# A change to a kernel

A Trainium2 kernel in raw Bass. Each change is traced through the code before it is run; then its result is given, and at the end why.

## The inputs

From the reference program:

~~~python
kernel_name = 'mk_adj_resnorm_d4_adj_r2_0cf339'
~~~

The reference program's inputs, by name, type and shape:

~~~text
x: float32 [32, 256, 128]
adj: float32 [256, 256]
L0_gnn_W1: float32 [256, 128]
L0_gnn_b1: float32 [256]
L0_gnn_g1: float32 [256]
L0_gnn_be1: float32 [256]
L0_gnn_W2: float32 [128, 256]
L0_gnn_b2: float32 [128]
L0_gnn_g2: float32 [128]
L0_gnn_be2: float32 [128]
L1_gnn_W_lin: float32 [128, 128]
L1_gnn_W_val: float32 [128, 128]
L1_gnn_a: float32 [4, 32]
L1_gnn_W_out: float32 [128, 128]
L1_gnn_src: int32 [256]
L1_gnn_dst: int32 [256]
L2_gnn_W1: float32 [128, 256]
L2_gnn_W2: float32 [256, 512]
L2_gnn_W3: float32 [512, 128]
L3_gnn_W: float32 [128, 128]
L3_gnn_a: float32 [256, 1]
~~~

## The kernel

This version passes the check below. Parts that the changes do not touch are left out, as marked.

~~~python
from contextlib import ExitStack
import concourse.bass as bass
from concourse import mybir
F32 = mybir.dt.float32
F32R = mybir.dt.float32r
I32 = mybir.dt.int32
ALU = mybir.AluOpType
ACT = mybir.ActivationFunctionType
AX_X = mybir.AxisListType.X
P = 128
B, N, D = 32, 256, 128
T = N // P
E = 256
ET = E // P
# ... lines 15 to 18 left out
GA, GB = H2A // P, H2B // P
Q = B // 2
IT = Q // 2
W = 2 * N
# ... lines 23 to 27 left out
def build(nc, x, adj, adj_t, w1_t, w2_t, bn_cols, wv_t, wq_t, a_head, wo_t, src,
          dst, edge_cols, l2w1, l2w2, l2w3, l3w, l3a, l3w_t, out):
    ctx = ExitStack()
    with ctx:
        def sb(name, shape, dt=F32, scope=ctx):
            return scope.enter_context(nc.sbuf_tensor(name, shape, dt))
        def sem(name):
            return ctx.enter_context(nc.semaphore(name))
        def hilo(name, shape, scope=ctx):
            return sb(name + "_hi", shape, F32R, scope), sb(name + "_lo", shape, F32R, scope)
        psum = ctx.enter_context(nc.psum_tensor("psum", [P, 8, 512], F32))
        def bank(k, n=1):
            return psum[:, k:k + n, :]
        def gathered_bank(s):
            return bank(2 + 2 * s, 2)
        def in_turn(*makers):
            made = []
            for k, make in enumerate(makers):
                scope = ctx if k == len(makers) - 1 else ExitStack()
# ... lines 47 to 50 left out
        ident = sb("ident", [P, P])
        ones = sb("ones", [P, P])
        iota_row = sb("iota_row", [P, N])
        iota_col = sb("iota_col", [P, T])
        adjs, wv_lo = in_turn(lambda c: sb("adjs", [P, 2, T, N], scope=c), lambda c: sb("wv_lo", [P, 2, ET, 2, D], F32R, c))
        adj_sb, adjt_sb = adjs[:, 0], adjs[:, 1]
        a_hat, wv_hi = in_turn(lambda c: hilo("a_hat", [P, T, N], c), lambda c: sb("wv_hi", [P, 2, ET, 2, D], F32R, c))
        wgt = hilo("wgt", [P, T, N])
        mask = sb("mask", [P, T, N])
        w1_raw, attn_t = in_turn(lambda c: sb("w1_raw", [P, H0], scope=c), lambda c: sb("attn_t", [P, ET, P], scope=c))
        x3_hi, (w1t, w2t, wvq) = in_turn(
            lambda c: sb("x3_hi", [P, 2, T, 2, D], F32R, c),
            lambda c: (hilo("w1t", [P, H0], c), sb("w2t", [P, H0 // P, D], scope=c), sb("wvq", [P, 2, D], scope=c)))
        wot = sb("wot", [P, D])
        head_a = sb("head_a", [P, HEADS])
        l2w1_raw, esb = in_turn(lambda c: sb("l2w1_raw", [P, H2A], scope=c), lambda c: sb("esb", [P, 2, ET, P // 2], scope=c))
        l2w1_s = hilo("l2w1_s", [P, H2A])
        l2w2_raw = sb("l2w2_raw", [P, GA, H2B])
        l2w2_s = hilo("l2w2_s", [P, GA, H2B])
        l2w3_s = sb("l2w3_s", [P, GB, D])
        l3w_s = sb("l3w_s", [P, D])
        l3wt_s = sb("l3wt_s", [P, D])
# ... lines 73 to 75 left out
        ext_lo, (sel, reset, same) = in_turn(
            lambda c: sb("ext_lo", [P, 2, 2, 2, N], F32R, c),
            lambda c: (sb("sel", [P, T, 2, E], F32R, c),
                       sb("reset", [P, 2, E], scope=c), sb("same", [P, 2, E], scope=c)))
        sel_src_t = sb("sel_src_t", [P, ET, N], F32R)
        log_a = sb("log_a", [P, E])
        scope_x = ExitStack()
        x0 = hilo("x0", [P, 2, T, 2, D], scope_x)
        scope_x.close()
# ... lines 85 to 95 stand in the diff
        picked, a_edge_done, log_ready = sem("picked"), sem("a_edge_done"), sem("log_ready")
        weights_split, wgt_ready = sem("weights_split"), sem("wgt_ready")
        bst1 = sb("bst1", [P, H0 // P, Q, 6])
        bst2 = sb("bst2", [P, Q, 6])
        bagg = sb("bagg", [P, 3, 2])
        bco = sb("bco", [P, 4, 3])
        scope_o = ExitStack()
# ... lines 103 to 109 stand in the diff
        h_stat, bn1_ready = sem("h_stat"), sem("bn1_ready")
        relu_ready, o_done, o_out = sem("relu_ready"), sem("o_done"), sem("o_out")
        o_stat, bn2_ready = sem("o_stat"), sem("bn2_ready")
        bn_chain, bn_var, bn_root, bn_eps = sem("bn_chain"), sem("bn_var"), sem("bn_root"), sem("bn_eps")
        def wait_apart(eng, own, signal, value):
            if not isinstance(value, int):
# ... lines 116 to 121 left out
        class LayerNorm:
            def __init__(self, tag, late):
# ... lines 124 to 132 left out
                self.root = sem(f"ln{tag}_root")
                self.one_stats, self.one_mean, self.one_var, self.one_root, self.one_rstd = (
                    (sem(f"ln{tag}_one_{k}") for k in ("stats", "mean", "var", "root", "rstd")) if late else [None] * 5)
# ... lines 136 to 149 left out
        def ln_var_eps(dve, p, ln):
# ... lines 151 to 153 left out
            dve.tensor_scalar(ln.v[:].rearrange("p s k -> p (s k)"), ln.ag[:].rearrange("p s k c -> p (s k) c")[:, :, 1],
                              LN_EPS, None, ALU.add).then_inc(ln.var, 1)
        def ln_power(pool, p, ln):
            pool.wait_ge(ln.var, p + 1 - ln.late)
            pool.tensor_tensor(ln.r[:].rearrange("p s k -> p (s k)"), ln.v[:].rearrange("p s k -> p (s k)"), mhalf[:],
                               ALU.pow).then_inc(ln.root, 1)
            pool.wait_ge(ln.root, p + 1 - ln.late)
            pool.tensor_tensor(ln.b[:].rearrange("p s k -> p (s k)"), ln.m[:].rearrange("p s k -> p (s k)"),
                               ln.r[:].rearrange("p s k -> p (s k)"), ALU.mult).then_inc(ln.rstd, 1)
# ... lines 163 to 167 left out
        def first_moments(dve, q, ln, shared):
# ... lines 169 to 179 left out
            dve.tensor_scalar(ln.v[:, s], ln.ag[:, s, :, 1], LN_EPS, None, ALU.add).then_inc(ln.one_var, 1)
        def first_power(pool, q, ln, shared):
# ... lines 182 to 184 left out
            if shared:
                pool.wait_ge(ln.one_root, q + 1)
                pool.tensor_tensor(ln.b[:, s], ln.m[:, s], ln.r[:, s], ALU.mult).then_inc(ln.one_rstd, 1)
# ... lines 188 to 194 left out
        def first_scale(act, q, ln, ks, done):
            s = q % 2
            act.wait_ge(ln.one_rstd, q + 1)
            for k in ks:
                y = xn[:, q, k // 2, k % 2, :]
                i = act.activation(y, y, ACT.Identity, bias=ln.b[:, s, k:k + 1], scale=ln.r[:, s, k:k + 1])
            i.then_inc(done, 1)
        def ln_root(act, p, ln):
            act.wait_ge(ln.mean, p + 1)
            act.activation(ln.v[:].rearrange("p s k -> p (s k)"), ln.ag[:].rearrange("p s k c -> p (s k) c")[:, :, 1],
                           ACT.Sqrt, bias=eps[:]).then_inc(ln.var, 1)
# ... lines 206 to 208 left out
        def ln_apply(dve, y, dst_of, p, s, ln):
            dve.wait_ge(ln.rstd, p + 1 - ln.late)
            for k in range(4):
                i = dve.tensor_scalar(dst_of(k // 2, k % 2), y(s, k // 2, k % 2), ln.ag[:, s, k, 0:1],
                                      ln.r[:, s, k:k + 1], ALU.subtract, ALU.mult)
            i.then_inc(ln.done, 1)
        def ln_scale(act, y, p, s, ln):
            act.wait_ge(ln.rstd, p + 1 - ln.late)
            for k in range(4):
                i = act.activation(y(s, k // 2, k % 2), y(s, k // 2, k % 2), ACT.Identity, bias=ln.b[:, s, k:k + 1],
                                   scale=ln.r[:, s, k:k + 1])
            i.then_inc(ln.done, 1)
        def three(pe, o, lhs, rhs, start, stop):
            pe.matmul(o, lhs[0], rhs[0], start=start, stop=False)
            pe.matmul(o, lhs[0], rhs[1], start=False, stop=False)
            return pe.matmul(o, lhs[1], rhs[0], start=False, stop=stop)
        bnt_ready, t1_done = sem("bnt_ready"), sem("t1_done")
        x1_hi, x1_lo = sem("x1_hi"), sem("x1_lo")
        x1_half_hi, x1_half_lo = sem("x1_half_hi"), sem("x1_half_lo")
# ... lines 228 to 234 stand in the diff
        xs_hi, xs_lo = sem("xs_hi"), sem("xs_lo")
        pt_done, pt_hi, pt_lo = sem("pt_done"), sem("pt_hi"), sem("pt_lo")
        h1_done, h1_hi, h1_lo = sem("h1_done"), sem("h1_hi"), sem("h1_lo")
        qt_done, qt_hi, qt_lo = sem("qt_done"), sem("qt_hi"), sem("qt_lo")
# ... lines 239 to 249 left out
        def row(p):
            return lambda s, t, j: xn[:, 2 * p + s, t, j, :]
        def last_sum(s, t, j):
            return ob[:, s, t, j, :]
        x_nat = x.rearrange("b (t n) d -> n t b d", n=P)
        out_nat = out.rearrange("b (t n) d -> n t b d", n=P)
        aggt, pt, s3 = in_turn(lambda c: hilo("aggt", [P, 2, W], c),
                               lambda c: hilo("pt", [P, 2, W], c), lambda c: hilo("s3", [P, 2, T, 2, D], c))
        x3_lo, l1 = in_turn(lambda c: sb("x3_lo", [P, 2, T, 2, D], F32R, c), lambda c: sb("l1", [P, 2, W], scope=c))
        setup1 = ExitStack()
        edge_i = sb("edge_i", [P, 2, E], I32, scope=setup1)
        edge_f = sb("edge_f", [P, 2, E], scope=setup1)
        key_row = sb("key_row", [P, E], scope=setup1)
        less = sb("less", [P, ET, E], scope=setup1)
        ecol_bc = sb("ecol_bc", [P, 2, ET, P], scope=setup1)
# ... lines 265 to 270 stand in the diff
        ext_hi = sb("ext_hi", [P, 2, 2, 2, N], F32R, late1)
        axt = sb("axt", [P, 2, W], scope=late1)
        late1.close()
        bnt = sb("bnt", [P, 2, W])
# ... lines 275 to 277 left out
        perm = sb("perm", [P, ET, E], scope=setup2)
        sorted_bc = sb("sorted_bc", [P, 2, E], scope=setup2)
        ssrc = sb("ssrc", [P, T, E], scope=setup2)
        sdst = sb("sdst", [P, T, E], scope=setup2)
        prod = sb("prod", [P, T, E], scope=setup2)
        diff = sb("diff", [P, 2, E], scope=setup2)
        sq = sb("sq", [P, T, N], scope=setup2)
        adj_dst = sb("adj_dst", [P, T, E], scope=setup2)
# ... lines 286 to 289 left out
        ecol_i = sb("ecol_i", [P, 2, ET], I32)
# ... lines 291 to 294 left out
        dinv = sb("dinv", [P, T])
        root = sb("root", [P, T])
        soft = sb("soft", [P, 2, 4, N])
# ... lines 298 to 304 left out
        hraw = sb("hraw", [P, H0 // P, Q, W], scope=scope0)
        scope0.close()
        vall = sb("vall", [P, ET, B, D])
        scope3 = ExitStack()
        g1 = sb("g1", [P, 2, 2, 2, E], scope=scope3)
        scope3.close()
        qt = hilo("qt", [P, 2, GA, W])
        h1, h2 = in_turn(lambda c: hilo("h1", [P, 2, 2, T, H2A], c), lambda c: sb("h2", [P, 2, GB, W], scope=c))
        SMALL = 4
        HALF = P // 2
        SM_STEPS, SM_EXP, SM_RESULT = 10, 5, 9
# ... lines 316 to 346 stand in the diff
                    for t in range(T):
                        sp.dma_start(out_nat[:, t, bass.ds(4 * p + 2 * s, 2), :], ob[:, s, t, :, :]).then_inc(stored[s], 16)
            def store_half(p, s, j):
                q = 2 * p + s
                sp.dma_start(out_nat[:, :, 2 * q + j, :], xn[:, q, :, j, :]).then_inc(stored[s], 16)
            for j in range(2):
                sp.wait_ge(ln1.done, 2 * IT + j + 1)
                store_half(IT - 1, 0, j)
            for s in range(2):
                sp.wait_ge(ln3.done, 2 * (IT - 2) + s + 1)
                for j in range(2):
                    store_half(IT - 2, s, j)
            for j in range(2):
                sp.wait_ge(ln1.done, 2 * IT + 2 + j + 1)
                store_half(IT - 1, 1, j)
            for s in range(2):
                sp.wait_ge(stored[s], 32 * IT)
        @block.gpsimd
        def _(pool):
            steps = [0]
            def link(ins):
                steps[0] += 1
                ins.then_inc(pc, 1)
# ... lines 370 to 379 stand in the diff
            pool.iota(iota_col[:], pattern=[[P, T]], base=0, channel_multiplier=1,
# ... lines 381 to 394 stand in the diff
            pool.tensor_scalar(key_row[:], edge_f[:, 0, :], float(E), None, ALU.mult)
            link(pool.tensor_scalar(key_col[:], ecol_f[:, 0, :], float(E), None, ALU.mult))
            pool.tensor_tensor(key_row[:], key_row[:], iota_row[:, 0:E], ALU.add)
            link(pool.tensor_tensor(key_col[:], key_col[:], iota_col[:, 0:ET], ALU.add))
# ... lines 399 to 404 stand in the diff
            for k in range(2):
                for t in range(ET):
                    i = pool.tensor_scalar(ecol_bc[:, k, t, :], ones[:], ecol_f[:, k, t:t + 1], None, ALU.mult)
            i.then_inc(edges_ranked, 1)
            pool.wait_ge(s_wts, 16 * 12)
            pairs = ((l2w1_s, l2w1_raw[:]), (l2w2_s, l2w2_raw[:]))
            for hl, raw in pairs:
                i = pool.tensor_copy(hl[0][:], raw)
            link(i)
# ... lines 414 to 420 stand in the diff
            pool.tensor_tensor(wgt[1][:], sq[:], wgt[0][:], ALU.subtract).then_inc(wgt_ready, 1)
            pool.wait_ge(sorted_out, 1)
            for t in range(T):
# ... lines 424 to 427 left out
            link(pool.memset(diff[:], 1.0))
            pool.tensor_tensor(sel[:, :, 0, :], ssrc[:], sdst[:], ALU.add)
            pool.tensor_copy(sel[:, :, 1, :], sdst[:]).then_inc(sel_ready, 1)
            pool.tensor_tensor(diff[:, 0, 1:E], sorted_bc[:, 0, 1:E], sorted_bc[:, 0, 0:E - 1], ALU.subtract)
            link(pool.tensor_tensor(diff[:, 1, 0:E - 1], sorted_bc[:, 0, 1:E], sorted_bc[:, 0, 0:E - 1], ALU.subtract))
            link(pool.tensor_scalar(same[:], diff[:], 0.0, None, ALU.is_equal))
            pool.tensor_scalar(reset[:], same[:], 1.0, BIG, ALU.subtract, ALU.mult)
# ... lines 435 to 438 left out
            pool.tensor_tensor(prod[:], adj_dst[:], ssrc[:], ALU.mult).then_inc(picked, 1)
            def split_x1(p, s, first):
# ... lines 441 to 445 left out
                pool.tensor_copy(x1s[0][:, s], xn[:, q]).then_inc(x1_hi, 1)
                wait_apart(pool, pz, x1_hi, q + 1)
                pool.tensor_tensor(x1s[1][:, s], xn[:, q], x1s[0][:, s], ALU.subtract).then_inc(x1_lo, 1)
# ... lines 449 to 470 left out
            def split_x(p, s, first):
# ... lines 472 to 476 left out
                pool.tensor_copy(xs[0][:, s], xn[:, q]).then_inc(xs_hi, 1)
                wait_apart(pool, pz, xs_hi, q + 1)
                pool.tensor_tensor(xs[1][:, s], xn[:, q], xs[0][:, s], ALU.subtract).then_inc(xs_lo, 1)
            def split_x3(p, first):
                for s in range(2):
# ... lines 482 to 485 left out
                    pool.tensor_copy(x3_hi[:, s], xn[:, q]).then_inc(x3_hi_ok, 1)
                    wait_apart(pool, pz, x3_hi_ok, q + 1)
                    pool.tensor_tensor(x3_lo[:, s], xn[:, q], x3_hi[:, s], ALU.subtract).then_inc(x3_lo_ok, 1)
# ... lines 489 to 503 left out
            pool.wait_ge(ve_out, Q // 2)
# ... lines 505 to 514 left out
            pool.wait_ge(ve_out, Q)
            pool.wait_ge(sm, 2 * SM_STEPS)
            with pool.Fori(2, IT - 2) as p:
# ... lines 518 to 523 left out
            def sixth_shift(s):
                pool.wait_ge(ln0.rstd, IT - 3 + 2 + s + 1)
                pool.tensor_tensor(ln0.b[:, s], ln0.m[:, s], ln0.r[:, s], ALU.mult).then_inc(ln0.root, 1)
# ... lines 527 to 539 left out
        @block.vector
        def _(dve):
            steps = [0]
            def link(ins):
# ... lines 544 to 569 stand in the diff
            def h_stats(q):
                wait_apart(dve, dc, h_out, q + 1)
                for k in range(H0 // P):
                    i = dve.bn_stats(bst1[:, k, q, :], hraw[:, k, q, :])
                i.then_inc(h_stat, 1)
            def last_stats(q, s):
                dve.wait_ge(h_done, q + 1)
                for k in range(H0 // P):
                    i = dve.bn_stats(bst1[:, k, q, :], bank(2 + 2 * s + k)[:, 0, :])
                i.then_inc(h_stat, 1)
# ... lines 580 to 604 stand in the diff
            for s in range(2):
                last_stats(Q - 2 + s, s)
            dve.wait_ge(h_stat, Q)
            cs = [0]
# ... lines 609 to 612 left out
            def coefficients(ks, stats, bias, gamma, beta, turn):
                mean, rstd, scale, shift = (bco[:, c, ks] for c in range(4))
                for n, k in enumerate(range(ks.start, ks.stop)):
# ... lines 616 to 618 left out
                if turn == 2:
                    dve.tensor_scalar(bagg[:, ks, 1], bagg[:, ks, 1], BN_EPS, None, ALU.add).then_inc(bn_eps, 1)
                bn_link(dve.tensor_tensor(mean, bagg[:, ks, 0], bias, ALU.add))
                if turn == 2:
                    dve.tensor_copy(oraw[:, Q - 1, :], bank(1)[:, 0, :]).then_inc(o_out, 1)
                bn_link(dve.tensor_tensor(shift, bias, mean, ALU.subtract))
# ... lines 625 to 627 left out
                bn_link(dve.tensor_tensor(scale, rstd, gamma, ALU.mult))
                bn_link(dve.tensor_tensor(shift, shift, scale, ALU.mult))
                return dve.tensor_tensor(shift, shift, beta, ALU.add)
            coefficients(slice(0, 2), [bst1[:, k].rearrange("p q c -> p (q c)") for k in range(2)],
# ... lines 632 to 639 left out
            with dve.Fori(0, IT - 1) as p:
# ... lines 641 to 646 left out
            dve.wait_ge(o_stat, Q)
            coefficients(slice(2, 3), [bst2[:].rearrange("p q c -> p (q c)")],
# ... lines 649 to 653 left out
                ln_var_eps(dve, p, ln)
            def apply(p, ln):
                for s in range(2):
                    ln_apply(dve, row(p), lambda t, j: row(p)(s, t, j), p, s, ln)
# ... lines 658 to 664 stand in the diff
                for s in range(2):
                    sum0_slot(p, s)
            def leaky_slot(p, s):
                dve.wait_ge(z_ready, 2 * p + s + 1)
                dve.scalar_tensor_tensor(out=l1[:, s, :], in0=z1[:, s, :], scalar=SLOPE, in1=z1[:, s, :],
                                         op0=ALU.mult, op1=ALU.max).then_inc(l_ready, 1)
# ... lines 671 to 679 left out
            def apply0(p):
                dve.wait_ge(ln0.rstd, p + 1 - ln0.late)
                for k in range(4):
                    y = row(p)(0, k // 2, k % 2)
                    i = dve.tensor_scalar(y, y, ln0.ag[:, 0, k, 0:1], ln0.r[:, 0, k:k + 1], ALU.subtract, ALU.mult)
                i.then_inc(ln0_done[0], 2)
            dve.wait_ge(o_done, Q)
# ... lines 687 to 692 left out
            rev = slice(None, None, -1)
            def take_scores(half):
                dve.wait_ge(e_done, (half + 1) * Q // 2)
# ... lines 696 to 720 left out
            def x1_high_low(q, j):
                dve.wait_ge(x1_hi if j else x1_half_hi, q + 1)
                dve.tensor_tensor(x1s[1][:, q, :, j, :], xn[:, q, :, j, :], x1s[0][:, q, :, j, :],
                                  ALU.subtract).then_inc(x1_lo if j else x1_half_lo, 1)
            def x1_low(q):
                dve.wait_ge(x1_hi, q + 1)
                dve.tensor_tensor(x1s[1][:, q % 2], xn[:, q], x1s[0][:, q % 2], ALU.subtract).then_inc(x1_lo, 1)
# ... lines 728 to 777 left out
            def add(p, s, done, psum_bank, ln):
                q = 2 * p + s
                dve.wait_ge(done, q + 1)
                dve.tensor_tensor(xn[:, q], bank(psum_bank)[:, 0, :].rearrange("p (t j d) -> p t j d", t=T, j=2), xn[:, q],
                                  ALU.add).then_inc(ln.added, 1)
            def weighted_low(p, s):
                dve.wait_ge(wv_hi_ok, 2 * p + s + 1)
                dve.tensor_tensor(wv_lo[:, s], wv[:, s], wv_hi[:, s], ALU.subtract).then_inc(wv_lo_ok, 1)
# ... lines 786 to 791 left out
            def xs_low(q):
                dve.wait_ge(xs_hi, q + 1)
                dve.tensor_tensor(xs[1][:, q], xn[:, q], xs[0][:, q], ALU.subtract).then_inc(xs_lo, 1)
# ... lines 795 to 808 left out
            def pt_low(p, s):
                dve.wait_ge(pt_hi, 2 * p + s + 1)
                dve.tensor_tensor(pt[1][:, s, :], bank(4 + s)[:, 0, :], pt[0][:, s, :], ALU.subtract).then_inc(pt_lo, 1)
            def h1_low(p, s):
                dve.wait_ge(h1_hi, 2 * p + s + 1)
                dve.scalar_tensor_tensor(out=h1[1][:, s].rearrange("p j t f -> p (j t f)"),
                                         in0=bank(2 * s, 2).rearrange("p k c -> p (k c)"), scalar=0.0,
                                         in1=h1[0][:, s].rearrange("p j t f -> p (j t f)"),
                                         op0=ALU.max, op1=ALU.subtract).then_inc(h1_lo, 1)
            def qt_low(p, s):
                dve.wait_ge(qt_hi, 2 * p + s + 1)
                dve.tensor_tensor(qt[1][:, s], bank(2 * s, 2), qt[0][:, s], ALU.subtract).then_inc(qt_lo, 1)
            def s3_low(p, s):
                dve.wait_ge(s3_hi, 2 * p + s + 1)
                dve.tensor_tensor(s3[1][:, s], bank(s)[:, 0, :].rearrange("p (t j d) -> p t j d", t=T, j=2),
                                  s3[0][:, s], ALU.subtract).then_inc(s3_lo, 1)
# ... lines 825 to 841 left out
            def highest(p):
                dve.wait_ge(tm_done, 2 * p + 2)
                dve.wait_ge(s12_ok, 2 * p + 2)
                dve.tensor_tensor(zm[:, 0], m3[:], s12[:, :, 0, :], ALU.add).then_inc(m_step, 1)
                dve.wait_ge(m_step, 3 * p + 1)
                dve.scalar_tensor_tensor(out=zm[:, 1], in0=zm[:, 0], scalar=SLOPE, in1=zm[:, 0],
                                         op0=ALU.mult, op1=ALU.max).then_inc(m_step, 1)
                dve.wait_ge(m_step, 3 * p + 2)
                dve.tensor_scalar(zm[:, 2], zm[:, 1], -1.0, None, ALU.mult).then_inc(m_step, 1)
            def leaky3(p, s):
                dve.wait_ge(zt_ready, 2 * p + s + 1)
                z = soft[:, s].rearrange("p k n -> p (k n)")
                dve.scalar_tensor_tensor(out=z, in0=z, scalar=SLOPE, in1=z, op0=ALU.mult, op1=ALU.max).then_inc(lk_ready, 1)
            def turned_low(p, slots=(0, 1)):
                for s in slots:
                    dve.wait_ge(ext_hi_ok, 2 * p + s + 1)
                    dve.tensor_tensor(ext_lo[:, s].rearrange("p j t n -> p (j t n)"),
                                      bank(2 * s, 2).rearrange("p k c -> p (k c)"),
                                      ext_hi[:, s].rearrange("p j t n -> p (j t n)"), ALU.subtract).then_inc(ext_lo_ok, 1)
# ... lines 861 to 936 left out
            def slot_scores(p, s, c, ok):
                for k in range(4):
                    to = soft[:, s, k, 0:D] if c else wv[:, s, k // 2, k % 2, :]
# ... lines 940 to 942 left out
            def end_norm_stats(n):
# ... lines 944 to 959 left out
                dve.tensor_scalar(ln0.v[:, s], ln0.ag[:, s, :, 1], LN_EPS, None, ALU.add).then_inc(ln0.var, 1)
# ... lines 961 to 978 left out
            def end_maxima(s):
                dve.wait_ge(s2_done, 2 * L + s + 1)
                for k in L3_ORDER:
                    dve.tensor_tensor_reduce(out=soft[:, s, k, :], in0=bank(s)[:, 0, (k % 2) * N:(k % 2 + 1) * N],
                                             in1=mask[:, k // 2, :], scale=1.0, scalar=-2 * BIG, op0=ALU.add,
                                             op1=ALU.max, accum_out=m3[:, s, k:k + 1]).then_inc(tm_done, 1)
            def end_highest(s):
                dve.wait_ge(tm_done, 2 * L + 4 * s + 4)
                dve.wait_ge(own_ok, 2 + s + 1)
                dve.tensor_tensor(zm[:, 0, s], m3[:, s], s12[:, s, 0, :], ALU.add).then_inc(m_step, 1)
                dve.wait_ge(m_step, 3 * L + 3 * s + 1)
                dve.scalar_tensor_tensor(out=zm[:, 1, s], in0=zm[:, 0, s], scalar=SLOPE, in1=zm[:, 0, s],
                                         op0=ALU.mult, op1=ALU.max).then_inc(m_step, 1)
                dve.wait_ge(m_step, 3 * L + 3 * s + 2)
                dve.tensor_scalar(zm[:, 2, s], zm[:, 1, s], -1.0, None, ALU.mult).then_inc(m_step, 1)
            def end_leaky(s):
                for n, k in enumerate(L3_ORDER):
                    dve.wait_ge(zt_ready, 2 * L + 4 * s + n + 1)
                    z = soft[:, s, k, :]
                    dve.scalar_tensor_tensor(out=z, in0=z, scalar=SLOPE, in1=z, op0=ALU.mult, op1=ALU.max).then_inc(lk_ready, 1)
# ... lines 999 to 1007 left out
            def fin_norm_stats(s, j):
# ... lines 1009 to 1018 left out
                dve.tensor_scalar(ln1.v[:, s, j::2], ln1.ag[:, s, j::2, 1], LN_EPS, None, ALU.add).then_inc(ln1.var, 1)
# ... lines 1020 to 1117 left out
            for j in range(2):
                end_add(L, 1, j, 0, ri_last, ln1.added)
                fin_norm_stats(1, j)
            for j in range(2):
# ... lines 1122 to 1152 stand in the diff
            for s in range(2):
                act.wait_ge(h_stat, Q - 1 + s)
                h_raw(Q - 2 + s, s)
            act.wait_ge(edges_sorted, 1)
            act.activation(sorted_bc[:], bank(6)[:, 0, :].rearrange("p (a e) -> p a e", a=2), ACT.Copy)
            act.activation(wa[:].rearrange("p k d -> p (k d)"), bank(7)[:, 0, D:3 * D], ACT.Copy)
            act.activation(sorted_col[:], bank(7)[:, 0, 0:ET], ACT.Copy).then_inc(sorted_out, 1)
            def bn_sqrt(ks, turn):
                act.wait_ge(bn_var, turn)
                act.activation(bco[:, 1, ks], bagg[:, ks, 1], ACT.Sqrt, bias=eps[:]).then_inc(bn_root, 1)
            bn_sqrt(slice(0, 2), 1)
            act.wait_ge(bn1_ready, 1)
            with act.Fori(0, Q) as q:
                for k in range(H0 // P):
                    act.activation(hraw[:, k, q, :], hraw[:, k, q, :], ACT.Relu, bias=bco[:, 3, k:k + 1],
# ... lines 1168 to 1170 left out
            act.activation(adj_dst[:], bank(6)[:, 0, :].rearrange("p (t e) -> p t e", t=T), ACT.Copy).then_inc(adj_dst_out, 1)
            act.wait_ge(bn2_ready, 1)
            def gathered_slot(p, s):
                act.wait_ge(g_done, 2 * p + s + 1)
                act.activation(g1[:, s].rearrange("p j k e -> p j (k e)"), gathered_bank(s), ACT.Copy).then_inc(g_out, 1)
# ... lines 1176 to 1178 left out
            def projected(p, s):
                q = 2 * p + s
                act.wait_ge(z_done, q + 1)
                act.activation(z1[:, s, :], bank(2 + 2 * s)[:, 0, :], ACT.Copy).then_inc(z_ready, 1)
                act.wait_ge(ve_done, q + 1)
                act.activation(vall[:, :, bass.ds(2 * q, 2), :],
                               bank(3 + 2 * s)[:, 0, :].rearrange("p (t j d) -> p t j d", t=ET, j=2), ACT.Copy).then_inc(ve_out, 1)
# ... lines 1186 to 1191 left out
            def bn_out_slot(p, s, first):
# ... lines 1193 to 1195 left out
                act.activation(bnt[:, s, :], oraw[:, q, :], ACT.Identity, bias=bco[:, 3, 2:3], scale=bco[:, 2, 2:3]).then_inc(bnt_ready, 1)
            def x1_high(q, j):
                act.wait_ge(ln0_done[j], q + 1)
                act.activation(x1s[0][:, q, :, j, :], xn[:, q, :, j, :], ACT.Copy).then_inc(x1_hi if j else x1_half_hi, 1)
            def x1_high_both(q):
                act.wait_ge(ln0_done[q % 2], 4)
                act.wait_ge(g_done, q - 1)
                act.activation(x1s[0][:, q % 2], xn[:, q], ACT.Copy).then_inc(x1_hi, 1)
            def xs_high(q):
                act.wait_ge(ln1.done, q + 1)
                act.wait_ge(ln1.one_scaled, q + 1)
                act.activation(xs[0][:, q], xn[:, q], ACT.Copy).then_inc(xs_hi, 1)
            def edge_log():
                act.wait_ge(a_edge_done, 1)
                act.activation(log_a[:], bank(6)[:, 0, 0:E], ACT.Ln, bias=log_eps[:]).then_inc(log_ready, 1)
# ... lines 1211 to 1213 left out
            def weighted_high(p, s, first):
# ... lines 1215 to 1217 left out
                act.activation(wv_hi[:, s], wv[:, s], ACT.Copy).then_inc(wv_hi_ok, 1)
            def y1_turned(p, s, psum_bank):
                act.wait_ge(y1_done, 2 * p + s + 1)
                act.activation(y1t[:, s, :], bank(psum_bank)[:, 0, :], ACT.Copy).then_inc(y1_out, 1)
# ... lines 1222 to 1273 left out
            def pt_high(p, s):
                act.wait_ge(pt_done, 2 * p + s + 1)
                act.activation(pt[0][:, s, :], bank(4 + s)[:, 0, :], ACT.Copy).then_inc(pt_hi, 1)
# ... lines 1277 to 1280 left out
            def qt_high(p, s):
                act.wait_ge(qt_done, 2 * p + s + 1)
                act.activation(qt[0][:, s], bank(2 * s, 2), ACT.Copy).then_inc(qt_hi, 1)
# ... lines 1284 to 1286 left out
            def s3_high(p, s):
                act.wait_ge(s3_done, 2 * p + s + 1)
                act.activation(s3[0][:, s], bank(s)[:, 0, :].rearrange("p (t j d) -> p t j d", t=T, j=2),
                               ACT.Copy).then_inc(s3_hi, 1)
# ... lines 1291 to 1296 left out
            def exps(p, s):
                act.wait_ge(m_step, 3 * p + 3)
                act.wait_ge(lk_ready, 2 * p + s + 1)
                for k in range(4):
                    i = act.activation(soft[:, s, k, :], soft[:, s, k, :], ACT.Exp, bias=zm[:, 2, s, k:k + 1],
                                       accum_out=rs[:, s, k:k + 1])
                i.then_inc(ex_ready, 1)
            def turned_exps(p, s):
                act.wait_ge(exr_done, 2 * p + s + 1)
                act.activation(ext_hi[:, s].rearrange("p j t n -> p (j t n)"),
                               bank(2 * s, 2).rearrange("p k c -> p (k c)"), ACT.Copy).then_inc(ext_hi_ok, 1)
            def attended(p, s):
                act.wait_ge(ax_done, 2 * p + s + 1)
                act.activation(axt[:, s, :], bank(2 * s)[:, 0, :], ACT.Copy).then_inc(ax_out, 1)
# ... lines 1311 to 1362 left out
            def end_sums(s):
                act.wait_ge(own_ok, 2 + s + 1)
                for n, k in enumerate(L3_ORDER):
                    act.wait_ge(tm_done, 2 * L + 4 * s + n + 1)
                    act.activation(soft[:, s, k, :], soft[:, s, k, :], ACT.Identity, bias=s12[:, s, 0, k:k + 1]).then_inc(zt_ready, 1)
            def end_exps(s, j):
                act.wait_ge(m_step, 3 * L + 3 * s + 3)
                for n in (2 * j, 2 * j + 1):
                    k = L3_ORDER[n]
                    act.wait_ge(lk_ready, 2 * L + 4 * s + n + 1)
                    i = act.activation(soft[:, s, k, :], soft[:, s, k, :], ACT.Exp, bias=zm[:, 2, s, k:k + 1],
                                       accum_out=rs[:, s, k:k + 1])
                i.then_inc(ex_ready, 1)
            def end_copied(u, j, base):
# ... lines 1377 to 1379 left out
                act.activation(h2[:, u % 2, j, :], bank(base + j)[:, 0, :], ACT.Copy).then_inc(ext_hi_ok, 1)
            def end_attended(u, j, base):
                act.wait_ge(ax_done, 2 * M + 2 * u + j + 1)
                act.activation(axt[:, u % 2, j * N:(j + 1) * N], bank(base + j)[:, 0, 0:N], ACT.Copy).then_inc(ax_out, 1)
# ... lines 1384 to 1417 left out
            for u, base in ((0, 6), (1, 4)):
                for j in range(2):
                    end_copied(u, j, base)
# ... lines 1421 to 1439 left out
            for s in range(2):
                act.wait_ge(ln0.root, IT - 3 + s + 1)
                for k in range(4):
                    y = row(M)(s, k // 2, k % 2)
                    i = act.activation(y, y, ACT.Identity, bias=ln0.b[:, s, k:k + 1], scale=ln0.r[:, s, k:k + 1])
# ... lines 1445 to 1451 stand in the diff
            spin(4, 7)
            pe.wait_ge(dinv_ready, 1)
            for t in range(T):
# ... lines 1455 to 1461 stand in the diff
                    for t in range(T):
                        i = three(pe, bank(s)[:, 0, j * N:(j + 1) * N], [h[:, s, t, j, :] for h in x0],
                                  [h[:, t, :] for h in a_hat], t == 0, t == T - 1)
                i.then_inc(agg_done, 1)
            def hidden0(q, s, first):
                pe.wait_ge(agg_lo, q + 1)
                if not first:
                    pe.wait_ge(h_out, q - 1)
                for k in range(H0 // P):
                    i = three(pe, bank(2 + 2 * s + k)[:, 0, :], [h[:, k * P:(k + 1) * P] for h in w1t],
# ... lines 1472 to 1478 stand in the diff
            with pe.Fori(2, IT) as p:
                for s in range(2):
                    hidden0(2 * p - 2 + s, s, False)
                    aggregate(2 * p + s, s)
            for s in range(2):
                hidden0(Q - 2 + s, s, False)
# ... lines 1485 to 1488 left out
            pe.wait_ge(s_wts, 16 * 12)
            pe.wait_ge(s_small, 16 * SMALL)
            for k in range(2):
                pe.matmul(bank(7)[:, 0, (k + 1) * D:(k + 2) * D], l3a_s[:, k:k + 1].broadcast_to([P, P]), l3wt_s[:], start=True, stop=True)
# ... lines 1493 to 1508 left out
            with pe.Fori(1, IT) as p:
# ... lines 1510 to 1518 left out
            pe.wait_ge(o_out, Q)
# ... lines 1520 to 1548 left out
            def project(p):
                for s in range(2):
                    pe.wait_ge(g_out, 2 * p + s + 1)
                    pe.matmul(bank(2 + 2 * s)[:, 0, :], wvq[:, 1, :], g1[:, s, :, 0, :], start=True, stop=True).then_inc(z_done, 1)
# ... lines 1553 to 1762 left out
            pe.wait_ge(ln0.added, Q)
# ... lines 1764 to 1770 left out
            pe.wait_ge(z_ready, Q - 1)
            attend1(1, 1, 2)
            pe.wait_ge(ve_out, Q)
# ... lines 1774 to 1894 left out
~~~

## The check

Each version is built for the chip and then run in the instruction-level simulator with its race detector on. The run must end, and the outputs must be finite and agree with the reference within bounds. A version can fail by a data race, a semaphore race, a deadlock, NaN or inf, wrong values, a read of memory that it has not written, or a refusal by the build. The simulator fills memory that was never written with NaN and refuses most reads of bytes that still belong to an earlier tile.

## Change 1, to the kernel above

~~~diff
--- before.py
+++ after.py
@@ -85,11 +85,11 @@
         keep_x = sb("keep_x", [P, Q, W])
         xn = keep_x[:].rearrange("p q (t j d) -> p q t j d", t=T, j=2)
         oraw = keep_x
-        s_adj, s_small, s_edge, s_wts = sem("in_adj"), sem("in_small"), sem("in_edge"), sem("in_weights")
+        s_adj, s_small, s_edge, s_wts = [sem(f"in_adj{t}") for t in range(T)], sem("in_small"), sem("in_edge"), sem("in_weights")
         pz = sem("constants")
         dc, pc = sem("setup_chain_vector"), sem("setup_chain_pool")
         deg_ready, deg_root, dinv_ready, dinv_spread = sem("deg_ready"), sem("deg_root"), sem("dinv_ready"), sem("dinv_spread")
-        at_ready, a_hat_ready = sem("at_ready"), sem("a_hat_ready")
+        at_ready, at_scaled, a_hat_hi, a_hat_ready = sem("at_ready"), sem("at_scaled"), sem("a_hat_hi"), sem("a_hat_ready")
         keys_compared, ranks_ready = sem("keys_compared"), sem("ranks_ready")
         edges_ranked, edges_sorted, sorted_out = sem("edges_ranked"), sem("edges_sorted"), sem("sorted_out")
         sel_ready, adj_dst_done, adj_dst_out = sem("sel_ready"), sem("adj_dst_done"), sem("adj_dst_out")
@@ -103,7 +103,8 @@
         ob = sb("ob", [P, 2, T, 2, D], scope=scope_o)
         scope_o.close()
         xin = sb("xin", [P, 2, T, 2, D])
-        x_in = [sem("x_in0"), sem("x_in1")]
+        x_in = [sem(f"x_in{k}") for k in range(4)]
+        FIRST_LOADS = 32 * (Q // 4)
         agg_done, agg_hi, agg_lo = sem("agg_done"), sem("agg_hi"), sem("agg_lo")
         x0_hi, x0_lo = sem("x0_hi"), sem("x0_lo")
         h_done, h_out = sem("h_done"), sem("h_out")
@@ -228,7 +229,6 @@
         g_done, g_out, e_done = sem("g_done"), sem("g_out"), sem("e_done")
         z_done, z_ready, l_ready = sem("z_done"), sem("z_ready"), sem("l_ready")
         ve_done, ve_out = sem("ve_done"), sem("ve_out")
-        x_in2 = [sem("x_again0"), sem("x_again1")]
         sm = sem("softmax_chain")
         sm_exp, sm_t1, sm_t2 = sem("softmax_exp"), sem("scores_turned"), sem("attn_turned")
         wv_ready, wv_hi_ok, wv_lo_ok, y1_done, y1_out, o1_done = sem("wv_ready"), sem("wv_hi_ok"), sem("wv_lo_ok"), sem("y1_done"), sem("y1_out"), sem("o1_done")
@@ -265,6 +265,7 @@
         degm = sb("degm", [P, T, N], scope=setup1)
         degc = sb("degc", [P, 3, T], scope=setup1)
         at1 = sb("at1", [P, T, N], scope=setup1)
+        off_diag = sb("off_diag", [P, T, N], scope=setup1)
         setup1.close()
         late1 = ExitStack()
         y1t = sb("y1t", [P, 2, W], scope=late1)
@@ -316,31 +317,36 @@
         block = ctx.enter_context(nc.Block())
         @block.sync
         def _(sp):
-            sp.dma_start(adj_sb, adj.rearrange("(t p) m -> p t m", p=P)).then_inc(s_adj, 16)
-            sp.dma_start(adjt_sb, adj_t.rearrange("(t p) m -> p t m", p=P)).then_inc(s_adj, 16)
-            def load_x(s, q, to):
-                sp.dma_start(xin[:, s, 0, :, :], x_nat[:, 0, bass.ds(2 * q, 2), :]).then_inc(to[s], 16)
-                sp.dma_start(xin[:, s, 1, :, :], x_nat[:, 1, bass.ds(2 * q, 2), :]).then_inc(to[s], 16)
-            load_x(0, 0, x_in)
-            load_x(1, 1, x_in)
+            for t in range(T):
+                sp.dma_start(adj_sb[:, t, :], adj[t * P:(t + 1) * P, :]).then_inc(s_adj[t], 16)
+            def first_load(q, k):
+                for t in range(T):
+                    sp.dma_start(xn[:, 4 + k, t, :, :], x_nat[:, t, bass.ds(2 * q, 2), :]).then_inc(x_in[k], 16)
+            def load_x(s, q):
+                for t in range(T):
+                    sp.dma_start(xin[:, s, t, :, :], x_nat[:, t, bass.ds(2 * q, 2), :]).then_inc(x_in[s], 16)
+            for k in range(2):
+                first_load(k, k)
             sp.dma_start(w1_raw[:], w1_t).then_inc(s_small, 16)
+            for k in range(2, 4):
+                first_load(k, k)
+            for k, v in enumerate((src, dst)):
+                sp.dma_start(edge_i[:, k, :], v.partition_broadcast(P)).then_inc(s_edge, 16)
+            sp.dma_start(ecol_i[:].rearrange("p a t -> p (a t)"), edge_cols).then_inc(s_edge, 16)
             sp.dma_start(w2t[:], w2_t.rearrange("(k p) o -> p k o", p=P)).then_inc(s_small, 16)
             sp.dma_start(bnp[:], bn_cols).then_inc(s_small, 16)
             sp.dma_start(l3a_s[:], l3a).then_inc(s_small, 16)
-            for k, v in enumerate((src, dst)):
-                sp.dma_start(edge_i[:, k, :], v.partition_broadcast(P)).then_inc(s_edge, 16)
-            sp.dma_start(ecol_i[:].rearrange("p a t -> p (a t)"), edge_cols).then_inc(s_edge, 16)
+            with sp.Fori(1, Q // 4) as g:
+                for k in range(4):
+                    sp.wait_ge(x0_lo, 4 * g + k - 3)
+                    first_load(4 * g + k, k)
+            sp.wait_ge(x0_lo, Q)
+            for s in range(2):
+                load_x(s, s)
             with sp.Fori(1, IT) as p:
                 for s in range(2):
-                    sp.wait_ge(x0_lo, 2 * p + s - 1)
-                    load_x(s, 2 * p + s, x_in)
-            sp.wait_ge(x0_lo, Q)
-            load_x(0, 0, x_in2)
-            load_x(1, 1, x_in2)
-            with sp.Fori(1, IT) as p:
-                for s in range(2):
                     sp.wait_ge(ln0.added, 2 * p + s - 1)
-                    load_x(s, 2 * p + s, x_in2)
+                    load_x(s, 2 * p + s)
             with sp.Fori(0, IT - 2) as p:
                 for s in range(2):
                     sp.wait_ge(ln3.done, 2 * p + s + 1)
@@ -370,10 +376,14 @@
                 pool.wait_ge(pc, steps[0])
             pool.memset(ident[:], 0.0).then_inc(pz, 1)
             pool.memset(ones[:], 1.0).then_inc(pz, 1)
+            pool.memset(off_diag[:], 1.0).then_inc(pz, 1)
             pool.memset(eps[:], LN_EPS).then_inc(pz, 1)
-            pool.wait_ge(pz, 3)
+            pool.wait_ge(pz, 4)
             pool.affine_select(out=ident[:], in_=ident[:], compare_op=ALU.not_equal, fill=1.0, base=0,
                                pattern=[[-1, P]], channel_multiplier=1).then_inc(pz, 1)
+            for t in range(T):
+                pool.affine_select(out=off_diag[:, t, :], in_=off_diag[:, t, :], compare_op=ALU.not_equal, fill=0.0, base=t * P,
+                                   pattern=[[-1, N]], channel_multiplier=1).then_inc(pz, 1)
             pool.memset(head_a[:], 0.0).then_inc(pz, 1)
             pool.iota(iota_row[:], pattern=[[1, N]], base=0, channel_multiplier=0,
                       allow_small_or_imprecise_dtypes=True).then_inc(pz, 1)
@@ -381,14 +391,10 @@
                       allow_small_or_imprecise_dtypes=True).then_inc(pz, 1)
             pool.memset(log_eps[:], LOG_EPS).then_inc(pz, 1)
             pool.memset(mhalf[:], -0.5).then_inc(pz, 1)
-            pool.wait_ge(pz, 9)
+            pool.wait_ge(pz, 12)
             for h in range(HEADS):
                 pool.dma_start(head_a[h * DH:(h + 1) * DH, h:h + 1],
                                a_head[h * DH:(h + 1) * DH, :]).then_inc(s_wts, 16)
-            for to, frm in ((wvq[:, 0, :], wv_t), (wvq[:, 1, :], wq_t), (wot[:], wo_t),
-                            (l2w1_raw[:], l2w1), (l2w2_raw[:], l2w2.rearrange("(k p) g -> p k g", p=P)),
-                            (l2w3_s[:], l2w3.rearrange("(k p) g -> p k g", p=P)), (l3w_s[:], l3w), (l3wt_s[:], l3w_t)):
-                pool.dma_start(to, frm).then_inc(s_wts, 16)
             pool.wait_ge(s_edge, 48)
             pool.tensor_copy(edge_f[:], edge_i[:])
             link(pool.tensor_copy(ecol_f[:], ecol_i[:]))
@@ -399,6 +405,10 @@
             for t in range(ET):
                 i = pool.tensor_scalar(less[:, t, :], key_row[:], key_col[:, t:t + 1], None, ALU.is_lt)
             i.then_inc(keys_compared, 1)
+            for to, frm in ((wvq[:, 0, :], wv_t), (wvq[:, 1, :], wq_t), (wot[:], wo_t),
+                            (l2w1_raw[:], l2w1), (l2w2_raw[:], l2w2.rearrange("(k p) g -> p k g", p=P)),
+                            (l2w3_s[:], l2w3.rearrange("(k p) g -> p k g", p=P)), (l3w_s[:], l3w), (l3wt_s[:], l3w_t)):
+                pool.dma_start(to, frm).then_inc(s_wts, 16)
             pool.wait_ge(ranks_ready, 1)
             for t in range(ET):
                 i = pool.tensor_scalar(perm[:, t, :], iota_row[:, 0:E], rank[:, t:t + 1], None, ALU.is_equal)
@@ -414,7 +424,8 @@
             for hl, raw in pairs:
                 i = pool.tensor_tensor(hl[1][:], raw, hl[0][:], ALU.subtract)
             i.then_inc(weights_split, 1)
-            pool.wait_ge(s_adj, 32)
+            for t in range(T):
+                pool.wait_ge(s_adj[t], 32)
             link(pool.tensor_tensor(sq[:], adjt_sb, adjt_sb, ALU.mult))
             link(pool.tensor_copy(wgt[0][:], sq[:]))
             pool.tensor_scalar(mask[:], adj_sb, 0.0, -BIG, ALU.is_equal, ALU.mult)
@@ -544,26 +555,23 @@
                 steps[0] += 1
                 ins.then_inc(dc, 1)
                 dve.wait_ge(dc, steps[0])
-            dve.wait_ge(pz, 4)
-            dve.wait_ge(s_adj, 32)
+            dve.wait_ge(pz, 7)
             for t in range(T):
-                blk = slice(t * P, (t + 1) * P)
-                dve.scalar_tensor_tensor(out=degm[:, t, :], in0=adj_sb[:, t, :], scalar=1.0, in1=adjt_sb[:, t, :],
-                                         op0=ALU.mult, op1=ALU.add, accum_out=degc[:, 0, t:t + 1])
-                i = dve.scalar_tensor_tensor(out=prod[:, t, blk], in0=adj_sb[:, t, blk], scalar=1.0, in1=ident[:],
+                dve.wait_ge(s_adj[t], 32)
+                i = dve.scalar_tensor_tensor(out=degm[:, t, :], in0=adj_sb[:, t, :], scalar=1.0, in1=off_diag[:, t, :],
                                              op0=ALU.mult, op1=ALU.mult, accum_out=degc[:, 1, t:t + 1])
             link(i)
-            dve.tensor_tensor(degc[:, 2, :], degc[:, 0, :], degc[:, 1, :], ALU.subtract).then_inc(deg_ready, 1)
-            dve.wait_ge(at_ready, 1)
+            dve.wait_ge(at_ready, T)
+            dve.tensor_tensor(degc[:, 2, :], degc[:, 0, :], degc[:, 1, :], ALU.add).then_inc(deg_ready, 1)
             for t in range(T):
                 blk = slice(t * P, (t + 1) * P)
                 i = dve.tensor_tensor(at1[:, t, blk], at1[:, t, blk], ident[:], ALU.add)
             link(i)
             dve.wait_ge(deg_root, 1)
             dve.reciprocal(dinv[:], root[:]).then_inc(dinv_ready, 1)
-            def x0_low(q, s):
+            def x0_low(q, k):
                 dve.wait_ge(x0_hi, q + 1)
-                dve.tensor_tensor(x0[1][:, s], xin[:, s], x0[0][:, s], ALU.subtract).then_inc(x0_lo, 1)
+                dve.tensor_tensor(x0[1][:, k % 2], xn[:, 4 + k], x0[0][:, k % 2], ALU.subtract).then_inc(x0_lo, 1)
             def agg_low(q, s):
                 dve.wait_ge(agg_hi, q + 1)
                 dve.tensor_tensor(aggt[1][:, s, :], bank(s)[:, 0, :], aggt[0][:, s, :], ALU.subtract).then_inc(agg_lo, 1)
@@ -580,25 +588,30 @@
             x0_low(0, 0)
             dve.wait_ge(dinv_spread, 1)
             for t in range(T):
-                i = dve.scalar_tensor_tensor(out=at1[:, t, :], in0=at1[:, t, :], scalar=dinv[:, t:t + 1],
-                                             in1=bank(0)[:, 0, 0:N], op0=ALU.mult, op1=ALU.mult)
-            link(i)
-            link(dve.tensor_copy(a_hat[0][:], at1[:]))
-            dve.tensor_tensor(a_hat[1][:], at1[:], a_hat[0][:], ALU.subtract).then_inc(a_hat_ready, 1)
+                dve.scalar_tensor_tensor(out=at1[:, t, :], in0=at1[:, t, :], scalar=dinv[:, t:t + 1],
+                                         in1=bank(0)[:, 0, 0:N], op0=ALU.mult, op1=ALU.mult).then_inc(at_scaled, 1)
+            for t in range(T):
+                dve.wait_ge(a_hat_hi, t + 1)
+                dve.tensor_tensor(a_hat[1][:, t, :], at1[:, t, :], a_hat[0][:, t, :], ALU.subtract).then_inc(a_hat_ready, 1)
             x0_low(1, 1)
-            dve.wait_ge(s_small, 16 * SMALL)
+            dve.wait_ge(s_small, 16)
             link(dve.tensor_copy(w1t[0][:], w1_raw[:]))
             dve.tensor_tensor(w1t[1][:], w1_raw[:], w1t[0][:], ALU.subtract)
             for s in range(2):
                 agg_low(s, s)
-                x0_low(2 + s, s)
+                x0_low(2 + s, 2 + s)
+            def pass1(p, k):
+                for s in range(2):
+                    agg_low(2 * p + s, s)
+                    x0_low(2 * p + 2 + s, k + s)
+                    h_stats(2 * p - 2 + s)
+            pass1(1, 0)
             dve.wait_ge(keys_compared, 1)
             dve.tensor_reduce(rank[:], less[:], AX_X, ALU.add).then_inc(ranks_ready, 1)
-            with dve.Fori(1, IT - 1) as p:
-                for s in range(2):
-                    agg_low(2 * p + s, s)
-                    x0_low(2 * p + 2 + s, s)
-                    h_stats(2 * p - 2 + s)
+            pass1(2, 2)
+            with dve.Fori(1, (IT - 2) // 2) as g:
+                for i in range(2):
+                    pass1(2 * g + i + 1, 2 * i)
             for s in range(2):
                 agg_low(Q - 2 + s, s)
                 h_stats(Q - 4 + s)
@@ -658,7 +671,7 @@
             def sum0_slot(p, s):
                 q = 2 * p + s
                 dve.wait_ge(t1_done, q + 1)
-                dve.wait_ge(x_in2[s], 32 * (p + 1))
+                dve.wait_ge(x_in[s], FIRST_LOADS + 32 * (p + 1))
                 dve.tensor_tensor(xn[:, q], bank(s)[:, 0, :].rearrange("p (t j d) -> p t j d", t=T, j=2),
                                   xin[:, s], ALU.add).then_inc(ln0.added, 1)
             def sum0(p):
@@ -1122,31 +1135,42 @@
                 fin_norm(1, j)
         @block.scalar
         def _(act):
-            def x0_high(p, s):
-                act.wait_ge(x_in[s], 32 * (p + 1))
-                act.activation(x0[0][:, s], xin[:, s], ACT.Copy).then_inc(x0_hi, 1)
+            def x0_high(q, k):
+                act.wait_ge(x_in[k], 32 * (q + 1))
+                act.activation(x0[0][:, k % 2], xn[:, 4 + k], ACT.Copy).then_inc(x0_hi, 1)
             def agg_high(q, s):
                 act.wait_ge(agg_done, q + 1)
                 act.activation(aggt[0][:, s, :], bank(s)[:, 0, :], ACT.Copy).then_inc(agg_hi, 1)
             def h_raw(q, s):
                 act.wait_ge(h_done, q + 1)
                 act.activation(hraw[:, :, q, :], bank(2 + 2 * s, 2), ACT.Copy).then_inc(h_out, 1)
+            for t in range(T):
+                act.dma_start(adjt_sb[:, t, :], adj_t[t * P:(t + 1) * P, :]).then_inc(s_adj[t], 16)
             act.preload_act_table_set("sqrt_and_others")
-            act.wait_ge(s_adj, 32)
-            act.activation(at1[:], adjt_sb, ACT.Copy).then_inc(at_ready, 1)
+            for t in range(T):
+                act.wait_ge(s_adj[t], 32)
+                act.activation(at1[:, t, :], adjt_sb[:, t, :], ACT.Copy, accum_out=degc[:, 0, t:t + 1]).then_inc(at_ready, 1)
+            act.wait_ge(deg_ready, 1)
+            act.wait_ge(pz, 12)
+            act.activation(root[:], degc[:, 2, :], ACT.Sqrt, bias=ones[:, 0:1]).then_inc(deg_root, 1)
             x0_high(0, 0)
-            act.wait_ge(deg_ready, 1)
-            act.wait_ge(pz, 9)
-            act.activation(root[:], degc[:, 2, :], ACT.Sqrt, bias=ones[:, 0:1]).then_inc(deg_root, 1)
+            for t in range(T):
+                act.wait_ge(at_scaled, t + 1)
+                act.activation(a_hat[0][:, t, :], at1[:, t, :], ACT.Copy).then_inc(a_hat_hi, 1)
             x0_high(0, 1)
             for s in range(2):
                 agg_high(s, s)
-                x0_high(1, s)
-            with act.Fori(1, IT - 1) as p:
+                x0_high(0, 2 + s)
+            def pass1(p, g, k):
                 for s in range(2):
                     h_raw(2 * p - 2 + s, s)
                     agg_high(2 * p + s, s)
-                    x0_high(p + 1, s)
+                    x0_high(g, k + s)
+            for i in range(2):
+                pass1(1 + i, 1, 2 * i)
+            with act.Fori(1, (IT - 2) // 2) as g:
+                for i in range(2):
+                    pass1(2 * g + i + 1, g + 1, 2 * i)
             for s in range(2):
                 h_raw(Q - 4 + s, s)
                 agg_high(Q - 2 + s, s)
@@ -1445,7 +1469,7 @@
                 i.then_inc(ln3.done, 1)
         @block.tensor
         def _(pe):
-            pe.wait_ge(pz, 9)
+            pe.wait_ge(pz, 12)
             def spin(n, psum_bank):
                 for _ in range(n):
                     pe.matmul(bank(psum_bank)[:, 0, 0:N], ident[:], iota_row[:], start=True, stop=True)
@@ -1455,7 +1479,6 @@
                 i = pe.transpose(bank(0)[:, 0, t * P:(t + 1) * P], dinv[:, t:t + 1].broadcast_to([P, P]), ident[:])
             i.then_inc(dinv_spread, 1)
             spin(4, 7)
-            pe.wait_ge(a_hat_ready, 1)
             def aggregate(q, s):
                 pe.wait_ge(x0_lo, q + 1)
                 for j in range(2):
@@ -1472,7 +1495,15 @@
                               [h[:, s, :] for h in aggt], True, True)
                 i.then_inc(h_done, 1)
             for s in range(2):
-                aggregate(s, s)
+                pe.wait_ge(x0_lo, s + 1)
+                for t in range(T):
+                    pe.wait_ge(a_hat_ready, t + 1)
+                    for j in range(2):
+                        o = bank(s)[:, 0, j * N:(j + 1) * N]
+                        pe.matmul(o, x0[0][:, s, t, j, :], a_hat[0][:, t, :], start=(t == 0 and j == 0), stop=False)
+                        pe.matmul(o, x0[0][:, s, t, j, :], a_hat[1][:, t, :], start=False, stop=False)
+                        i = pe.matmul(o, x0[1][:, s, t, j, :], a_hat[0][:, t, :], start=False, stop=(t == T - 1))
+                i.then_inc(agg_done, 1)
             for s in range(2):
                 hidden0(s, s, True)
                 aggregate(2 + s, s)
~~~

### Trace

1. Hunks in order.
 - `s_adj` becomes two semaphores; `at_scaled` and `a_hat_hi` are new.
 - `x_in` grows to four, with `FIRST_LOADS = 32 * (Q // 4)` = 128; `x_in2` goes.
 - `off_diag` [P,2,256] is added at the end of `setup1`.
 - SP queue: adj is loaded in halves, first-pass x goes to `xn[:, 4 + k]`, the second pass reuses `x_in[0..1]`, and small and edge loads are reordered.
 - Pool: `pz` grows from 9 to 12, and the weight DMAs move after `keys_compared`.
 - Pool's adjacency wait is now per half.
 - DVE: degree from `off_diag`, a_hat in halves, `s_small` wait 64 to 16, `pass1`, `ranks_ready` later.
 - `sum0_slot` wait changes.
 - ACT: adj_t DMAs, `accum_out` into `degc`, the high half of a_hat, `x0_high` over four slots.
 - PE: `pz` wait, the a_hat wait moves into the first aggregates, banks 0 and 1.

2. Does `xn[:, 4 + k]` overlap x0? `x0` is allocated in `scope_x`, which closes just before `keep_x`. Each x0 half is 2·2·2·128·4 = 4096 B, so x0 covers 8192 B. One `keep_x` row of q is 512·4 = 2048 B, so x0 lies under q 0..3 and slots 4..7 start just past it. `oraw` shares these rows but is a second-layer result that depends on the batch norm over all h, hence on every x0 read.

3. x slot counts with Q = 16, IT = 8. SP reloads slot k for q = 4g+k after `x0_lo >= 4g+k-3`. For g=1, k=0 that is 1, the end of q=0; for g=3, k=3 it is 12, the end of q=11. ACT rounds are 0 for q 0..3, 1 in `pass1(1..2)`, then 2 and 3 in the loop with g=1,2. DVE's `x0_low` runs q 4..7, then 8..15 with k = 0,1,2,3. Every wait asks for both DMAs of the round (32 per round), and the next pair is issued only after that wait has been passed. Each of `x_in[0..1]` ends at 4·32 = 128, so `FIRST_LOADS + 32 * (p + 1)` is exact.

4. Is x0 overwritten too soon? `agg_high(q,s)` waits `agg_done` before ACT writes the same parity slot for q+2, and `agg_done` follows `x0_lo`. This holds for the first trips, p=3 and p=6.

5. `pz`: four memsets, ident select 5, off_diag 6 and 7, head_a 8, two iotas 10, two memsets 12. DVE's 7 covers ident and off_diag; ACT's and PE's 12 cover everything. Use of `pz` inside `wait_apart` is left out.

6. Degree: the old value was sum(adj+adjt) minus diag(adj); the new one is sum(adjt) plus sum(adj off the diagonal), which is equal. `degc[:, 0]` is written by ACT before `at_ready`, and DVE waits `at_ready, T`. Each `s_adj[t]` receives exactly two DMAs and is awaited only at its total of 32. The ScalarE page of the Trainium skill gives ACTIVATE an accumulator output whichever table is read.

7. Can PE overwrite bank 0 while DVE reads the spread dinv there? DVE issues both scaling instructions, then the a_hat low of t=0, which increments `a_hat_ready`. PE's first write to bank 0 waits for that. The Vector queue is strict FIFO, and a later DVE instruction's increment stands behind the second scaling read, just as the unincremented `w1t[1]` write is covered by a later `agg_lo`. No cycle appears: `at_scaled`, `a_hat_hi` and `a_hat_ready` are met in turn.

8. PSUM bits: only t=0, j=0 has `start`. By the PSUM page, it clears the whole bank over the written quadrants; M is 128, so all four. The j=1 columns then have clear bits: their first matmul overwrites and later ones add. Bank 1, never written before, is treated the same way.

9. Space: `setup1` grows to about 15 KiB, while `late1` at the same base takes 4+8+4 = 16 KiB, so the peak there is not raised. Three more semaphores are net; the total is partly left out.

10. Weight DMAs: four head_a and eight others still give 16·12. They need nothing from the later waits, and `ranks_ready` after `pass1(1, 0)` needs ACT, PE and DVE work, none of which awaits Pool's perm.

11. What satisfies `dve.wait_ge(s_small, 16)`? SP issues `w1_raw` with `.then_inc(s_small, 16)`, then x loads 2 and 3 and the edge loads, then w2t, bnp and l3a_s, all with `.then_inc(s_small, 16)`. No SP wait stands between `w1_raw` and those three; the first `sp.wait_ge` comes after them. So up to four DMAs on one semaphore are in flight, with 64 in all. The old wait asked for 64, which only all four can give. The new 16 can be met by part of w1's increments and part of w2t's. The DMA page of the Trainium skill says a DMA's 16 come from engines finishing separately, that completion is not FIFO per issuing engine, and that two in-flight DMAs sharing a semaphore let such a wait pass early. Issue order closes nothing here.

12. Consequence: `link(dve.tensor_copy(w1t[0][:], w1_raw[:]))` may read w1_raw before it has landed. No other DVE wait before it concerns w1_raw. The other three transfers also lose DVE's direct wait for 64; `bnp` is used later by coefficients whose surrounding lines are partly left out, so nothing is claimed there.

13. Weighing: x slots, a_hat halves, bank bits and `pz` counts close. The `s_small` wait at 16 does not: increments of different DMAs can meet it on the printed schedule, whatever the timing. The expected failure is a semaphore race, reported at that wait, with the w1_raw data race as its shadow. A pass would need the checker to treat one queue's DMAs as completing in order.

Verdict before the run: it fails with a semaphore race (chance of passing: 12 in 100).

### Result

The version failed with a semaphore race.

~~~text
SemaphoreRace: DVE (I-756) waits for semaphore $102 in_small >= 16, which can be met by SP (I-58) (incremented it to 16) and also by SP (I-68) (incremented it to 64): on hardware the wait may pass after either.
~~~

## Trying a fix

Steps 11 and 12 already found this: DVE's `in_small >= 16` (I-756, $102) can be met at SP's I-58, which brings the count to 16, or at I-68, which brings it to 64. The repair can separate `w1_raw` from the other loads and restore DVE's full wait before `bnp` is likely read.

~~~diff
--- before.py
+++ after.py
@@ -87,4 +87,5 @@
         oraw = keep_x
         s_adj, s_small, s_edge, s_wts = [sem(f"in_adj{t}") for t in range(T)], sem("in_small"), sem("in_edge"), sem("in_weights")
+        s_w1 = sem("in_w1")
         pz = sem("constants")
         dc, pc = sem("setup_chain_vector"), sem("setup_chain_pool")
@@ -312,5 +313,5 @@
         qt = hilo("qt", [P, 2, GA, W])
         h1, h2 = in_turn(lambda c: hilo("h1", [P, 2, 2, T, H2A], c), lambda c: sb("h2", [P, 2, GB, W], scope=c))
-        SMALL = 4
+        SMALL = 3
         HALF = P // 2
         SM_STEPS, SM_EXP, SM_RESULT = 10, 5, 9
@@ -328,5 +329,5 @@
             for k in range(2):
                 first_load(k, k)
-            sp.dma_start(w1_raw[:], w1_t).then_inc(s_small, 16)
+            sp.dma_start(w1_raw[:], w1_t).then_inc(s_w1, 16)
             for k in range(2, 4):
                 first_load(k, k)
@@ -595,5 +596,5 @@
                 dve.tensor_tensor(a_hat[1][:, t, :], at1[:, t, :], a_hat[0][:, t, :], ALU.subtract).then_inc(a_hat_ready, 1)
             x0_low(1, 1)
-            dve.wait_ge(s_small, 16)
+            dve.wait_ge(s_w1, 16)
             link(dve.tensor_copy(w1t[0][:], w1_raw[:]))
             dve.tensor_tensor(w1t[1][:], w1_raw[:], w1t[0][:], ALU.subtract)
@@ -619,4 +620,5 @@
                 last_stats(Q - 2 + s, s)
             dve.wait_ge(h_stat, Q)
+            dve.wait_ge(s_small, 16 * SMALL)
             cs = [0]
             def bn_link(ins):
~~~

Only the `w1_raw` load raises `s_w1`, so 16 means that it has landed. The other three loads give `s_small` 48, which PE and DVE await in full. The added DVE wait cannot deadlock, since SP issues those loads before its first wait. Risks are one more semaphore, a left-out wait with a literal 64, and another race hidden behind this one. The closed count outweighs them. Chance of passing: 76 in 100.

The patched version stopped with an error in the simulator.

~~~text
RuntimeError: I-3886: start=False matmul into psum outside an open accumulation group in that PSUM bank (none started, already stopped, or the data belongs to another group): missing start=True?
~~~

### A second try, on top of the first

The run shows no semaphore race: the first fault is gone, and a second one that it hid stops the simulator. The message names a `start=False` matmul, I-3886, outside an open group; it does not print the bank. In PE's new first aggregates the two column halves of `bank(s)` are interleaved. Only t=0, j=0 starts, and at t=1 the third matmul of j=0 already carries `stop=True`, so both j=1 products of t=1 that follow without a start come after the stop. Step 8 counted the written-bits but not the stop. The repair can give each half a complete group before the next begins. Moving `stop` to the last j would also close it late enough, but still rests on one start covering columns that it does not name. The order of `aggregate`, j outside and t inside, avoids that and keeps the per-half waits.

~~~diff
--- before.py
+++ after.py
@@ -1499,9 +1499,9 @@
             for s in range(2):
                 pe.wait_ge(x0_lo, s + 1)
-                for t in range(T):
-                    pe.wait_ge(a_hat_ready, t + 1)
-                    for j in range(2):
+                for j in range(2):
+                    for t in range(T):
+                        pe.wait_ge(a_hat_ready, t + 1)
                         o = bank(s)[:, 0, j * N:(j + 1) * N]
-                        pe.matmul(o, x0[0][:, s, t, j, :], a_hat[0][:, t, :], start=(t == 0 and j == 0), stop=False)
+                        pe.matmul(o, x0[0][:, s, t, j, :], a_hat[0][:, t, :], start=(t == 0), stop=False)
                         pe.matmul(o, x0[0][:, s, t, j, :], a_hat[1][:, t, :], start=False, stop=False)
                         i = pe.matmul(o, x0[1][:, s, t, j, :], a_hat[0][:, t, :], start=False, stop=(t == T - 1))
~~~

Each half now has one start at t=0 and one stop at t=1, six matmuls in all, as in `aggregate`, which runs in the passing kernel. The start of j=1 clears bits only after j=0 is complete, so no sum is lost. The first write to bank 0 still waits for `a_hat_ready` 1, and the last matmul still raises `agg_done`. Wrong values or a race later in the run could still have been hidden. Chance of passing: 80 in 100.

The patched version passed the check.

The run confirms that both reported errors are gone in the simulator; the patched version was not run on a chip. Try 2's "both j=1 products of t=1" should read three matmuls. The patch gives up starting j=1 on the first `a_hat` half before the second is ready. The added DVE wait for 48 guesses at left-out reads of `bnp`, and no run tested it alone; it covers only reads that come after it, and whether another wait already orders those is not settled by the printed lines.

## Why change 1 failed

The rule for the first fault is the DMA page's in the Trainium skill: engines of one DMA finish independently, completion is not FIFO per issuing engine, and a wait over a shared semaphore can pass before the earlier DMA has landed. Before the change DVE accepted only the full 64, which needs all four loads. By that page a chip could copy stale `w1_raw` bytes into `w1t`; not run.

The second fault is one of group bounds: the simulator takes these `start=False` matmuls only inside an open accumulation group of their bank. Before the change these products went through `aggregate`, which ran each column half from start to stop before the next. The PSUM page bears on the written-bits alone: there one start clears the bits of the whole bank, and `last_mm` has no observable effect, so a chip would not be expected to lose a sum by the early stop. The second try therefore meets the simulator's rule on groups; it is the first try that removes a fault which a chip could meet.

The trace in hindsight. Step 11 decided the first fault, and step 13 ranked it first. The stale `w1_raw` read of step 12 has no opening in the patched version.

Step 8 read the bits as the PSUM page gives them but did not check where `stop` falls, and so step 13's finding that the bank bits close did not amount to a pass. The simulator refused that order of matmuls once the semaphore race was gone. Whether I-3886 stands after the stop at t=1, or is already the first j=1 matmul at t=0, the message does not settle; putting j outside removes both cases.

Step 9 left its semaphore total open, and step 5's `wait_apart` rested on left-out lines. The patched version adds one more semaphore, changes no `pz` count and passes the check.

To carry over. When a wait on a semaphore shared by several DMAs in flight is lowered from the total to an earlier multiple of 16, check whether other DMAs' increments can meet it; issue order on one queue does not tie the value to the first DMA. When a loop over accumulating matmuls is reordered, check where `stop` falls as well as where `start` does.
